# A change to a kernel

A Trainium2 kernel in raw Bass. Each change is traced through the code before it is run; then its result is given, and at the end why.

## The inputs

The reference program's inputs, by name, type and shape:

~~~text
L0_attn_x: float32 [4, 2048, 512]
L0_attn_wq: float32 [512, 512]
L0_attn_wk: float32 [512, 512]
L0_attn_wv: float32 [512, 512]
L0_attn_wo: float32 [512, 512]
L0_ffn_Wq: float32 [512, 512]
L0_ffn_bq: float32 [512]
L0_ffn_Wk: float32 [512, 512]
L0_ffn_bk: float32 [512]
L0_ffn_Wv: float32 [512, 512]
L0_ffn_bv: float32 [512]
L0_ffn_Wp: float32 [512, 512]
L0_ffn_bp: float32 [512]
L0_ffn_Wr: float32 [15, 512]
L0_ffn_br: float32 [15]
L0_ffn_Ws: float32 [2, 512]
L0_ffn_bs: float32 [2]
L0_ffn_temperature: float32 [16, 1, 1]
L0_ffn_query_embedding: float32 [16, 1, 32]
~~~

## The kernel

This version passes the check below. Parts that the changes do not touch are left out, as marked.

~~~python
from contextlib import ExitStack
import concourse.bass as bass
from concourse import mybir
F32 = mybir.dt.float32
F16 = mybir.dt.float16
BF16 = mybir.dt.bfloat16
I32 = mybir.dt.int32
ALU = mybir.AluOpType
ACT = mybir.ActivationFunctionType
AX = mybir.AxisListType
P = 128
B, S, D, H, HD = 4, 2048, 512, 16, 32
HG = P // HD
NG = H // HG
KC = D // P
NIG = B * NG
TT = S // P
NT = B * TT
BT = 4
BN = BT * P
NB = S // BN
QN = 512
NQ = S // QN
NBLK = NIG * NB
W6 = 6 * P
Q_, K_, V_, LQ_, LK_, LV_ = range(6)
NR, NS = 15, 2
NL = NR + NS
# ... lines 29 to 31 left out
NFIN = 5
# ... lines 33 to 44 left out
FIRST, LAST = -NB, NBLK
# ... lines 46 to 49 left out
def prepared(s):
    n = s + NB
    return n if 0 <= n < NBLK else None
def trailing(s):
    p = s + NB - 1
    return p if 0 <= p < NBLK else None
def ended(s):
    return s - 1 if attends(s - 1) else None
# ... lines 58 to 81 stand in the diff
    whi_d, wlo_d = scratch("whi_scratch", [NG, P, 6 * BN]), scratch("wlo_scratch", [NG, P, 6 * BN])
    xhi_d, xlo_d = scratch("xhi_scratch", [NT, P, KC * P]), scratch("xlo_scratch", [NT, P, KC * P])
    ohi_d, olo_d = scratch("ohi_scratch", [NT, P, NG, P]), scratch("olo_scratch", [NT, P, NG, P])
    hhi_d, hlo_d = scratch("hhi_scratch", [NT, P, NG, P]), scratch("hlo_scratch", [NT, P, NG, P])
    rden_d, rdl_d, rq_d = (nc.dram_tensor(name, [HG, BT * P], F32, kind="Internal").ap()
                           for name in ("rden_scratch", "rdl_scratch", "rq_scratch"))
    with ExitStack() as ctx:
# ... lines 89 to 99 left out
        def sb(name, shape, dt=F32):
            off = cursor[0]
            cursor[0] += size(shape, dt)
            return at(name, shape, dt, off)
# ... lines 104 to 109 left out
        bp, bg = sb("bp", [P, D]), sb("bg", [P, NL])
# ... lines 111 to 117 left out
        s_o, s_g, u_o, u_h, u_g = (sb(n, [P, 1]) for n in ("s_o", "s_g", "u_o", "u_h", "u_g"))
# ... lines 119 to 126 left out
        w_hi, w_lo = sb("w_hi", [P, 6, KC, P], F16), sb("w_lo", [P, 6, KC, P], F16)
        x_hi, x_lo = ([sb(f"{n}{i}", [P, BT, KC, P], F16) for i in range(2)] for n in ("x_hi", "x_lo"))
        fin = [sb(f"fin{i}", [P, 2, KC, P], F16) for i in range(NFIN)]
        y = [sb(f"y{i}", [P, D]) for i in range(2)]
# ... lines 131 to 137 stand in the diff
        mrow = sb("mrow", [P, S], F16)
        mone = sb("mone", [P, P], F16)
# ... lines 140 to 148 left out
        hm, rden, rden_c = sb("hm", [P, QN]), sb("rden", [P, QN]), sb("rden_c", [HG * BT, P])
        h_hi, h_lo = sb("h_hi", [P, QN], F16), sb("h_lo", [P, QN], F16)
        qb, sq = sb("qb", [P, BN]), sb("sq", [P, BN])
        rq_c, rq = sb("rq_c", [HG * BT, P]), sb("rq", [P, BN])
# ... lines 153 to 160 left out
        rdl_c, rdl, o1 = sb("rdl_c", [HG * BT, P]), sb("rdl", [P, BN]), sb("o1", [P, BN])
# ... lines 162 to 180 left out
        OUT = 4
        X1, X0, X2 = bank[5], bank[6], bank[7]
# ... lines 183 to 189 left out
        den_out, den_in, rden_out, rden_in, dl_out, dl_in, rdl_out, rdl_in, rq_out, rq_in = (
            sem(n) for n in ("den_out", "den_in", "rden_out", "rden_in", "dl_out", "dl_in", "rdl_out", "rdl_in", "rq_out", "rq_in"))
        settled, pool_const, dve_const, act_const, pool_pow = (
            sem(n) for n in ("settled", "pool_const", "dve_const", "act_const", "pool_pow"))
# ... lines 194 to 202 left out
        k_proj, khi_done, klo_done, ksq_done, kmax_mm, kmax_red = (
            sem(n) for n in ("k_proj", "khi_done", "klo_done", "ksq_done", "kmax_mm", "kmax_red"))
        q_proj, qb_done, ssq_mm, ss_kept, rn_done, rns_done, rq_mm, rq_kept, qs_done, qhi_done, qlo_done = (
            sem(n) for n in ("q_proj", "qb_done", "ssq_mm", "ss_kept", "rn_done", "rns_done", "rq_mm", "rq_kept", "qs_done",
                             "qhi_done", "qlo_done"))
        v_proj, v_kept = sem("v_proj"), sem("v_kept")
        kmx1_ready, bound_turned, bound_dve, flag_ready = (
            sem(n) for n in ("kmx1_ready", "bound_turned", "bound_dve", "flag_ready"))
        ql_proj, kl_proj, ql_part, kl_part, phq_done, phk_done, phk_turned, pk_kept = (
            sem(n) for n in ("ql_proj", "kl_proj", "ql_part", "kl_part", "phq_done", "phk_done", "phk_turned", "pk_kept"))
        scan_done, pz_ready, dl_mm, dl_kept, rdl_done = (sem(n) for n in ("scan_done", "pz_ready", "dl_mm", "dl_kept", "rdl_done"))
        at_done, am_ready, kv_done, kv_kept, state_ready, num_done, num_kept, o1_ready, ohi_done, olo_done = (
            sem(n) for n in ("at_done", "am_ready", "kv_done", "kv_kept", "state_ready", "num_done", "num_kept", "o1_ready", "ohi_done",
                             "olo_done"))
        scan_staged, scan_scored, scan_max, scan_turned, scan_row, scan_dve = (
            sem(n) for n in ("scan_staged", "scan_scored", "scan_max", "scan_turned", "scan_row", "scan_dve"))
        scored, exped, weighted, summed, out_kept, den_done, den_kept, rden_done, hm_done, hhi_done, hlo_done = (
            sem(n) for n in ("scored", "exped", "weighted", "summed", "out_kept", "den_done", "den_kept", "rden_done", "hm_done",
                             "hhi_done", "hlo_done"))
        fin_used, lg_kept, gate_z, gate_exp, gain_ready, f_dve, y_biased, yo_done, y_done = (
            sem(n) for n in ("fin_used", "lg_kept", "gate_z", "gate_exp", "gain_ready", "f_dve", "y_biased", "yo_done", "y_done"))
# ... lines 224 to 234 left out
        def _(sp):
# ... lines 236 to 253 left out
            def load_x(t):
                if t >= 2:
                    sp.wait_ge(x_turned, t - 1)
                sp.dma_start(x_in[t % 2][:], x_d[t // TT, token_rows(t), :]).then_inc(xt_loaded[t % 2], 16)
            def store_x(t):
                sp.wait_ge(xhi_kept, t + 1)
                sp.dma_start(xhi_d[t], xt_hi[t % 2][:].rearrange("p k n -> p (k n)")).then_inc(xt_stored[t % 2], 16)
                sp.wait_ge(xlo_kept, t + 1)
                sp.dma_start(xlo_d[t], xt_lo[t % 2][:].rearrange("p k n -> p (k n)")).then_inc(xt_stored[t % 2], 16)
            def load_block(n):
                first = (n // (NB * NG) * NB + n % NB) * BT
                for i in range(2):
                    sp.wait_ge(xt_stored[i], (first + BT) // 2 * 32)
                if n >= 2:
                    sp.wait_ge(ql_proj, n - 1)
                for tile, src in ((x_hi, xhi_d), (x_lo, xlo_d)):
                    sp.dma_start(tile[n % 2][:].rearrange("p t k n -> p t (k n)"),
                                 src[first:first + BT].rearrange("t p e -> p t e")).then_inc(xb_loaded[n % 2], 16)
            def load_weights(g, *mats):
                for a in mats:
                    sp.dma_start(w_hi[:, a].rearrange("p k n -> p (k n)"), whi_d[g, :, a * BN:(a + 1) * BN]).then_inc(w_loaded[a], 16)
                    sp.dma_start(w_lo[:, a].rearrange("p k n -> p (k n)"), wlo_d[g, :, a * BN:(a + 1) * BN]).then_inc(w_loaded[a], 16)
# ... lines 276 to 278 left out
            def store_o(n):
                sp.wait_ge(ohi_done, n + 1)
                sp.dma_start(ohi_d[block_tiles(n)].rearrange("t p n -> p t n"), o_hi[:].rearrange("p (t n) -> p t n", t=BT)
                             ).then_inc(o_stored, 16)
                sp.wait_ge(olo_done, n + 1)
                sp.dma_start(olo_d[block_tiles(n)].rearrange("t p n -> p t n"), o_lo[:].rearrange("p (t n) -> p t n", t=BT)
                             ).then_inc(o_stored, 16)
            def store_h_hi(m):
                sp.wait_ge(hhi_done, m + 1)
                sp.dma_start(hhi_d[block_tiles(m)].rearrange("t p n -> p t n"), h_hi[:].rearrange("p (t n) -> p t n", t=BT)
                             ).then_inc(h_stored, 16)
            def store_h_lo(m):
                sp.wait_ge(hlo_done, m + 1)
                sp.dma_start(hlo_d[block_tiles(m)].rearrange("t p n -> p t n"), h_lo[:].rearrange("p (t n) -> p t n", t=BT)
                             ).then_inc(h_stored, 16)
# ... lines 294 to 303 left out
            def load_y(t):
                if t >= 2:
                    sp.wait_ge(y_stored[t % 2], t // 2 * 16)
                sp.dma_start(y[t % 2][:], x_d[t // TT, token_rows(t), :]).then_inc(y_loaded[t % 2], 16)
            def store_y(t):
                sp.wait_ge(y_done, t + 1)
                sp.dma_start(out_d[t // TT, token_rows(t), :], y[t % 2][:]).then_inc(y_stored[t % 2], 16)
# ... lines 311 to 325 left out
            def pack(dst, scratch_d, src, out_sem, in_sem, i):
                sp.dma_start(scratch_d, src[::HD, :]).then_inc(out_sem, 16)
                sp.wait_ge(out_sem, (i + 1) * 16)
                sp.dma_start(dst[:], scratch_d.rearrange("h (t n) -> (h t) n", t=BT)).then_inc(in_sem, 16)
            def spread(dst, scratch_d, src, out_sem, in_sem, i, used):
                sp.dma_start(scratch_d.rearrange("h (t n) -> (h t) n", t=BT), src).then_inc(out_sem, 16)
# ... lines 332 to 405 stand in the diff
                sp.wait_ge(xt_stored[i], NT // 2 * 32)
            sp.wait_ge(o_stored, NBLK * 32)
            sp.wait_ge(h_stored, NBLK * 32)
        @block.gpsimd
        def _(pool):
# ... lines 411 to 437 left out
            def add_bias(t):
                pool.wait_ge(y_loaded[t % 2], (t // 2 + 1) * 16)
                g_.tensor_tensor(y[t % 2][:], y[t % 2][:], bp[:], ALU.add).then_inc(y_biased, 1)
            for t in range(TT):
# ... lines 442 to 456 stand in the diff
            s_ = nc.scalar
            act.wait_ge(temp_neg, 1)
            s_.activation(tnt[:], tnt[:], ACT.Exp).then_inc(act_const, 1)
            act.wait_ge(temp_one, 1)
            s_.activation(tnt[:], tnt[:], ACT.Ln).then_inc(act_const, 1)
            for g in range(NG):
                act.wait_ge(wraw_in[g], 16)
                act.wait_ge(n2_done, g)
                s_.activation(wsq[:], w_raw[g][:], ACT.Square).then_inc(wsq_ready, 1)
            act.wait_ge(wop_in, 16)
            act.wait_ge(const_in, N_CONST)
            for i in range(2):
                act.wait_ge(n2_done, NG + i)
                for k in range(2):
                    ins = s_.activation(wsq_flat[:, k * 2 * D:(k + 1) * 2 * D].rearrange("p (a n) -> p a n", a=2),
# ... lines 472 to 506 left out
            def split_q(n):
                g = n // NB % NG
                act.wait_ge(qs_done, n + 1)
                s_.activation(q_hi[n % NRING][:], qb[:], ACT.Identity, bias=c2[:, g:g + 1]).then_inc(qhi_done, 1)
# ... lines 511 to 554 left out
            def keep_out(m):
                act.wait_ge(weighted, (m + 1) * TT)
                act.wait_ge(hlo_done, m)
                s_.activation(hm[:], bank[OUT], ACT.Copy).then_inc(out_kept, 1)
            def keep_den(m):
                act.wait_ge(den_done, m + 1)
                act.wait_ge(hm_done, m)
                s_.activation(rden[:], X2, ACT.Copy).then_inc(den_kept, 1)
            def split_h(m):
                g = m // NB % NG
                act.wait_ge(hm_done, m + 1)
                act.wait_ge(h_stored, m * 32)
                s_.activation(h_hi[:], hm[:], ACT.Identity, bias=bvs[:, g:g + 1]).then_inc(hhi_done, 1)
# ... lines 568 to 582 left out
            def gate_exps(f):
                act.wait_ge(gate_z, f + 1)
                s_.activation(z[:], z[:], ACT.Exp).then_inc(gate_exp, 1)
            def step(s, wide):
                n, p, mp, t = prepared(s), trailing(s), ended(s), norm_tile(s)
                for kt in range(TT):
# ... lines 589 to 616 left out
                    if kt == 8 and n is not None:
                        phi_parts(X0, (kl_proj, n + 1), kl_part, (phq_done, n))
                    if kt == 9 and mp is not None:
                        split_h(mp)
                    if kt == 10 and n is not None:
# ... lines 622 to 644 stand in the diff
                            with act.Fori(0, BT) as j:
                                act.wait_ge(scan_scored, ig * SCANS + h * TT + q * BT + j + 1)
                                act.sem_inc(settled, 1)
                                for i, src in enumerate((q_hi[r], q_lo[r])):
                                    ins = s_.activation(scan_q[rows32(h), i, :], src[rows32(h), bass.ds(j * P, P)], ACT.Copy)
                                ins.then_inc(scan_staged, 1)
                    for s in range(ig * NQ, (ig + 1) * NQ):
                        step(s, True)
                with act.Else():
# ... lines 654 to 661 stand in the diff
            t_ = nc.tensor
            pe.wait_ge(pool_const, POOL_CONST)
            for g in range(NG):
                pe.wait_ge(wsq_ready, g + 1)
                for a in range(2):
                    for k in range(KC):
                        last = t_.matmul(bank[2 * g + a][:, 0:3 * P], ones[:], wsq[:, k, a * 3 * P:(a + 1) * 3 * P],
                                         start=(k == 0), stop=(k == KC - 1))
                last.then_inc(n2_done, 1)
            pe.wait_ge(n2_kept, NG)
            for i in range(2):
                pe.wait_ge(wsq_ready, NG + i + 1)
                for k in range(2):
                    for a in range(2):
                        last = t_.matmul(bank[4 + a], ones[:], wsq_flat[:, (2 * k + a) * D:(2 * k + a + 1) * D],
# ... lines 677 to 716 left out
            def total(m):
                pe.wait_ge(summed, (m + 1) * N_ADDS)
                for h in range(HG):
                    last = t_.matmul(X2[rows32(h), :], ones_v[:], acc[:, h, :], start=True, stop=True)
                last.then_inc(den_done, 1)
# ... lines 722 to 752 left out
            def numerators(p):
                for j in range(BT):
# ... lines 755 to 757 left out
                    for h in range(HG):
                        last = t_.matmul(X1[rows32(h), cols128(j)], vl[:, j, rows32(h)], am[:, h, j, :], start=False, stop=True,
                                         skip_group_check=True)
                last.then_inc(num_done, 1)
            def turn_r(n):
                pe.wait_ge(rns_done, n + 1)
                t_.transpose(X1[0:HG * BT, 0:P], rns[:].rearrange("p h t -> p (h t)"), ident[:]).then_inc(rq_mm, 1)
            def sum_k(n):
                pe.wait_ge(ksq_done, n + 1)
                t_.matmul(X1[0:HG, :], headmask_b[:], ksq[:], start=True, stop=True).then_inc(kmax_mm, 1)
            def turn_phk(n):
                pe.wait_ge(phk_done, n + 1)
# ... lines 770 to 783 stand in the diff
                    pe.wait_ge(fin_loaded[u % NFIN], (u // NFIN + 1) * 32)
                    for k in range(KC):
                        for i, w in ((0, wg_hi), (0, wg_lo), (1, wg_hi)):
                            last = t_.matmul(bk[:, j * NL:(j + 1) * NL], fin[u % NFIN][:, i, k, :], w[:, k, :],
                                             start=(k == 0 and i == 0 and w is wg_hi), stop=(k == KC - 1 and i == 1))
                    last.then_inc(fin_used, 1)
            def score(m, kt, wide):
# ... lines 791 to 794 left out
                for kk, qq in ((kh, qh), (kh, ql), (kl, qh)):
                    for h in range(HG):
                        last = t_.matmul(bank[h], kk[rows32(h), cols128(kt)], qq[rows32(h), :], start=(kk is kh and qq is qh),
# ... lines 798 to 803 left out
            def weigh(m, kt):
                i = m * TT + kt
                pe.wait_ge(exped, 2 * i + 2)
                if kt == 0:
                    pe.wait_ge(out_kept, m)
                for h in range(HG):
                    last = t_.matmul(bank[OUT][rows32(h), :], v[m // NB % 2][:, kt, rows32(h)], prob[i % 3][:, h, :],
                                     start=(kt == 0), stop=(kt == TT - 1))
                last.then_inc(weighted, 1)
            def step(s, wide):
                n, p, mp, t = prepared(s), trailing(s), ended(s), norm_tile(s)
                for kt in range(TT):
# ... lines 816 to 822 left out
                    if kt == 0 and n is not None:
                        pe.wait_ge(dl_kept, n)
                        query(n)
                    if kt == 1:
# ... lines 827 to 834 stand in the diff
                            pe.wait_ge(den_kept, mp + 1)
                        sum_q(n)
                        key(n)
                    if kt == 3 and p is not None:
                        pe.wait_ge(am_ready, 2 * p + 2)
                        pe.wait_ge(dl_kept, p + 1)
# ... lines 841 to 868 left out
                    if kt == 8 and n is not None:
                        project(X0, LK_, n, (2, 3)).then_inc(kl_proj, 1)
                        if n % NB == NB - 1:
                            pe.wait_ge(rq_kept, n + 1)
                            pe.wait_ge(kmx1_ready, n // NB + 1)
                            t_.transpose(X1[0:1, 0:HG], kmx1[:], ident[0:HG, 0:HG]).then_inc(bound_turned, 1)
                    if kt == 9 and n is not None:
                        pe.wait_ge(w_loaded[LQ_], (n // NB + 1) * 32)
# ... lines 877 to 881 left out
                    if kt == 10 and n is not None:
                        project(X2, LQ_, n, (2, 3)).then_inc(ql_proj, 1)
                    if kt == 11:
                        if n is not None:
                            pe.wait_ge(rq_kept, n + 1)
# ... lines 887 to 893 stand in the diff
                    if kt == 12 and out_tile(s) is not None:
                        if n is not None:
                            pe.wait_ge(ql_part, n + 1)
                        if mp is not None:
# ... lines 898 to 903 stand in the diff
                        pe.wait_ge(ql_part, n + 1)
                        if out_tile(s) is not None:
                            pe.wait_ge(yo_done, out_tile(s) + 1)
                        if gate_block(s) is not None:
# ... lines 908 to 917 stand in the diff
                        pe.wait_ge(am_ready, 2 * n + 1)
                        key_query(n, 1)
                        pe.wait_ge(kv_kept, n + 1)
                        if out_tile(s) is not None:
# ... lines 922 to 935 stand in the diff
                        with pe.Fori(0, TT) as r:
                            pe.wait_ge(scan_staged, ig * SCANS + h * TT + r + 2)
                            pe.wait_ge(scan_row, ig * SCANS + h * TT + r + 1)
                            for i in range(4):
                                keys = slice(i * 512, (i + 1) * 512)
                                kh, kl = k_hi[ig % 2], k_lo[ig % 2]
                                for kk, qi in ((kh, 0), (kh, 1), (kl, 0)):
                                    last = t_.matmul(bank[i], scan_q[rows32(h), qi, :], kk[rows32(h), keys],
                                                     start=(kk is kh and qi == 0), stop=(kk is kl))
                            last.then_inc(scan_scored, 1)
                            pe.wait_ge(scan_max, ig * SCANS + h * TT + r + 2)
                            t_.transpose(X1[:, 0:P], scan_m[:], ident[:]).then_inc(scan_turned, 1)
                    pe.wait_ge(scan_row, (ig + 1) * SCANS + 1)
                    for s in range(ig * NQ, (ig + 1) * NQ):
                        step(s, True)
                with pe.Else():
                    pe.sem_inc(scan_scored, SCANS)
# ... lines 953 to 971 stand in the diff
            def linker(sem_):
                count = [0]
                def link(ins):
                    count[0] += 1
                    ins.then_inc(sem_, 1)
# ... lines 977 to 1158 left out
            def split_q(n):
                g = n // NB % NG
                dve.wait_ge(qs_done, n + 1)
                dve.wait_ge(qhi_done, n + 1)
                v_.scalar_tensor_tensor(q_lo[n % NRING][:], qb[:], c2[:, g:g + 1], q_hi[n % NRING][:], ALU.add, ALU.subtract
                                        ).then_inc(qlo_done, 1)
# ... lines 1165 to 1196 left out
            def weigh_z(p):
                dve.wait_ge(phq_done, p + 1)
                v_.tensor_tensor(zc[:], zc[:], phqT[:], ALU.mult).then_inc(pz_ready, 1)
# ... lines 1200 to 1225 left out
            def add_up(m, kt):
                i = m * TT + kt
                dve.wait_ge(exped, 2 * i + 2)
                if kt == 1:
                    dve.wait_ge(den_done, m)
                    v_.tensor_tensor(acc[:], prob[(i - 1) % 3][:], prob[i % 3][:], ALU.add).then_inc(summed, 1)
                else:
                    dve.wait_ge(summed, m * N_ADDS + kt - 1)
                    v_.tensor_tensor(acc[:], acc[:], prob[i % 3][:], ALU.add).then_inc(summed, 1)
            def invert_den(m):
                dve.wait_ge(den_in, (m + 1) * 16)
                v_.reciprocal(rden_c[:], rden_c[:]).then_inc(rden_done, 1)
            def divide_h(m):
                dve.wait_ge(rden_in, (m + 1) * 16)
                dve.wait_ge(out_kept, m + 1)
                v_.tensor_tensor(hm[:], hm[:], rden[:], ALU.mult).then_inc(hm_done, 1)
            def split_h(m):
                g = m // NB % NG
                dve.wait_ge(hhi_done, m + 1)
                dve.wait_ge(h_stored, m * 32)
                v_.scalar_tensor_tensor(h_lo[:], hm[:], bvs[:, g:g + 1], h_hi[:], ALU.add, ALU.subtract).then_inc(hlo_done, 1)
# ... lines 1247 to 1262 stand in the diff
                    ins = v_.max(top8[:, j, :], lg[:, j, 0:NR])
                fl(ins)
                fl(v_.tensor_reduce(smax[:], lg[:, :, NR:NL], AX.X, ALU.max))
                v_.tensor_tensor(z[:, :, 0:NR], lg[:, :, 0:NR], top8[:, :, 0:1].broadcast_to([P, BT, NR]), ALU.subtract)
# ... lines 1267 to 1269 left out
            def gate_gains(f):
# ... lines 1271 to 1275 left out
                fl(v_.tensor_tensor(share[:, :, 0:NS], z[:, :, NR:NL], zrec[:, :, 1:2].broadcast_to([P, BT, NS]), ALU.mult))
                v_.tensor_tensor(share[:, :, 2], share[:, :, 0], share[:, :, 1], ALU.add)
                fl(v_.tensor_tensor(share[:, :, 3], zsum[:, :, 2], zrec[:, :, 0], ALU.mult))
# ... lines 1279 to 1285 stand in the diff
                for kt in range(TT):
                    if kt == 0 and p is not None:
                        mask(p, 1)
                    if kt == 0 and mp is not None:
# ... lines 1290 to 1306 left out
                        phi_k(n)
                    if kt == 10 and n is not None and n % NB == NB - 1 and n < NBLK - 1:
# ... lines 1309 to 1319 stand in the diff
                        mask(n, 0)
                        states(n)
                    if kt == 15 and out_tile(s) is not None:
                        add_h(out_tile(s))
                    if attends(s) and kt >= 2:
                        add_up(s, kt - 1)
# ... lines 1326 to 1333 stand in the diff
                        invert_den(mp)
                    if kt == 6 and n is not None and n % NB == NB - 1:
# ... lines 1336 to 1348 left out
                    if kt == 12 and mp is not None:
                        split_h(mp)
                    if kt == 13 and n is not None:
# ... lines 1352 to 1364 stand in the diff
                            i = ig * SCANS + h * TT + r
                            dve.wait_ge(scan_scored, i + 2)
                            v_.tensor_reduce(rowmax[:], ps[:, 0:4, :], AX.XY, ALU.max).then_inc(scan_dve, 1)
                            dve.wait_ge(scan_dve, i * SCAN_STEPS + 2)
                            v_.tensor_scalar(row32[:], rowmax[:], -1.0 / CROW, shift_c[:, g:g + 1], ALU.mult, ALU.add).then_inc(scan_dve, 1)
# ... lines 1370 to 1375 left out
                            dve.sem_inc(settled, 1)
                            v_.tensor_copy(mrow[h * HD:h * HD + 2, bass.ds(r * P, P)], X1[0:2, 0:P]).then_inc(scan_row, 1)
                with dve.Else():
                    dve.sem_inc(scan_dve, SCAN_STEPS * SCANS)
                    dve.sem_inc(scan_max, SCANS)
# ... lines 1381 to 1393 stand in the diff
    from concourse import mybir as mb
    from concourse.bass_utils import run_bass_kernel_spmd
# ... lines 1396 to 1418 left out
~~~

## The check

Each version is built for the chip and then run in the instruction-level simulator with its race detector on. The run must end, and the outputs must be finite and agree with the reference within bounds. A version can fail by a data race, a semaphore race, a deadlock, NaN or inf, wrong values, a read of memory that it has not written, or a refusal by the build. The simulator fills memory that was never written with NaN and refuses most reads of bytes that still belong to an earlier tile. The race detector takes semaphore waits and drains, with what follows from them, as order. Queue order serves between TensorE's matmuls and transposes, except in the row-tile case below; on another engine it does not order a compute instruction's write after an earlier compute instruction's read, whatever the distance. It also counts as data races, when nothing orders them, two engines on one PSUM bank and 32-partition quadrant, reads included; two matmuls from different row tiles of one tiling mode into one bank and quadrant; and two Pool instructions in which different Q7 cores both read or both write the same 16 partitions, the cores being counted from each operand's start partition. A wait on an engine's compute instruction covers its earlier compute instructions. Most reads of SBUF or PSUM bytes last written under another tensor's name are refused, padding included.

## Change 1, to the kernel above

~~~diff
--- before.py
+++ after.py
@@ -58,24 +58,41 @@
 def norm_tile(s):
     t = TT + s - FIRST
     return t if s >= FIRST and t < NT else None
-N_SPREAD = (B - 1) * NB
+LIGHT = LAST - NB
+LATE = {LIGHT: (4, 8, 12), LIGHT + 1: (4,), LIGHT + 2: (4, 8, 12), LIGHT + 3: (4, 8, 12)}
+N_FIRST = LIGHT - NB * NB
+N_GATED = (B - 1) * NB
+def n_out(s):
+    if s <= LIGHT:
+        return max(s - NB * NB, 0)
+    return N_FIRST + sum(len(LATE[i]) for i in range(LIGHT, min(s, LAST)))
+def out_tiles(s):
+    if LIGHT <= s < LAST:
+        return [(n_out(s) + i, slot) for i, slot in enumerate(LATE[s])]
+    return [(n_out(s), 12)] if n_out(s + 1) > n_out(s) else []
+def out_tile(s):
+    return n_out(s) if s < LIGHT and n_out(s + 1) > n_out(s) else None
 def gate_block(s):
+    if LIGHT + 2 <= s < LAST:
+        return N_GATED + s - LIGHT - 2
     f = (s + 1) // NB - NB
-    return f if (s + 1) % NB == 0 and 0 <= f < N_SPREAD else None
-def out_tile(s):
-    t = s - NB * NB
-    return t if 0 <= t < N_SPREAD * BT else None
+    return f if (s + 1) % NB == 0 and 0 <= f < N_GATED else None
+def gate_slot(s):
+    return 11 if s < LIGHT else 3
+def n_gated(s):
+    return sum(gate_block(i) is not None for i in range(FIRST, min(s, LAST)))
 USES = []
 for s_ in range(FIRST, LAST):
     if gate_block(s_) is not None:
         USES += [("g", gate_block(s_) * BT + j) for j in range(BT)]
-    if out_tile(s_) is not None:
-        USES += [("o", out_tile(s_)), ("h", out_tile(s_))]
-for f_ in range(N_SPREAD, B * NB):
-    USES += [("g", f_ * BT + j) for j in range(BT)]
-    for j_ in range(BT):
-        USES += [("o", f_ * BT + j_), ("h", f_ * BT + j_)]
+    for t_, _ in out_tiles(s_):
+        USES += [("o", t_), ("h", t_)]
+for t_ in range(n_out(LAST), NT):
+    if t_ % BT == 0 and t_ // BT >= n_gated(LAST):
+        USES += [("g", t_ + j) for j in range(BT)]
+    USES += [("o", t_), ("h", t_)]
 USE_AT = {use: i for i, use in enumerate(USES)}
+REST = range(n_out(LAST), NT)
 def build(nc, x_d, w6_d, wop_d, wg_d, bqkv_d, bp_d, bg_d, temp_d, qe_d, out_d):
     def scratch(name, shape):
         return nc.dram_tensor(name, shape, F16, kind="Internal").ap()
@@ -131,7 +148,7 @@
         NZ = NL + TOP
         lg, top8, smax = sb("lg", [P, BT, NL]), sb("top8", [P, BT, 8]), sb("smax", [P, BT, 1])
         z, zsum, zrec = sb("z", [P, BT, NZ]), sb("zsum", [P, BT, 3]), sb("zrec", [P, BT, 2])
-        share, gain, gain_h = sb("share", [P, BT, 4]), sb("gain", [P, BT]), sb("gain_h", [P, BT])
+        share, gain, gain_h = sb("share", [P, BT, 4]), sb("gain", [P, BT]), sb("gain_h", [P, 2, BT])
         ss, rn, rns = sb("ss", [P, BT * HG]), sb("rn", [P, BT * HG]), sb("rns", [P, HG, BT])
         kmx, kmx1, bound4, bound1 = sb("kmx", [HG, NB]), sb("kmx1", [HG, 1]), sb("bound4", [1, HG]), sb("bound1", [1, 1])
         flag = sb("flag", [1, 1], I32)
@@ -332,74 +349,107 @@
                 sp.wait_ge(out_sem, (i + 1) * 16)
                 sp.wait_ge(used, i)
                 sp.dma_start(dst[:], scratch_d.unsqueeze(1).broadcast_to([HG, HD, BT * P])).then_inc(in_sem, 16)
-            for s in range(FIRST, LAST + 1):
-                n, p, mp, t = prepared(s), trailing(s), ended(s), norm_tile(s)
+            for s in range(FIRST, LAST):
+                n, p, mp, t, o, f = prepared(s), trailing(s), ended(s), norm_tile(s), out_tile(s), gate_block(s)
                 more = n is not None and n % NB == NB - 1 and n < NBLK - 1
                 g = (n // NB + 1) % NG if more else None
-                if out_tile(s - 1) is not None:
-                    store_y(out_tile(s - 1))
-                if n is not None and n + 1 < NBLK:
-                    load_block(n + 1)
-                if gate_block(s) is not None:
+                for kt in range(TT):
+                    if kt == 0:
+                        if p is not None:
+                            sp.wait_ge(dl_kept, p + 1)
+                            pack(rdl_c, rdl_d, rdl, dl_out, dl_in, p)
+                        if f is not None:
+                            for j in range(BT):
+                                load_use("g", f * BT + j)
+                        if o is not None:
+                            load_use("o", o)
+                        if more:
+                            sp.wait_ge(q_proj, n + 1)
+                            load_weights(g, Q_)
+                    if kt == 2:
+                        if mp is not None:
+                            sp.wait_ge(den_kept, mp + 1)
+                            pack(rden_c, rden_d, rden, den_out, den_in, mp)
+                        if p is not None:
+                            sp.wait_ge(rdl_done, p + 1)
+                            spread(rdl, rdl_d, rdl_c[:], rdl_out, rdl_in, p, o1_ready)
+                    if kt == 3:
+                        if n_out(s) > n_out(s - 1):
+                            store_y(n_out(s) - 1)
+                        if o is not None:
+                            load_y(o)
+                        if more:
+                            sp.wait_ge(k_proj, n + 1)
+                            load_weights(g, K_)
+                        if n is not None and n + 1 < NBLK:
+                            load_block(n + 1)
+                        if o is not None and f is None:
+                            load_use("h", o)
+                        if t is not None and t + 1 < NT:
+                            load_x(t + 1)
+                    if kt == 5 and mp is not None:
+                        sp.wait_ge(rden_done, mp + 1)
+                        spread(rden, rden_d, rden_c[:], rden_out, rden_in, mp, hm_done)
+                    if kt == 7:
+                        if t is not None:
+                            store_x(t)
+                        if p is not None:
+                            store_o(p)
+                        if more:
+                            sp.wait_ge(v_proj, 2 * n + 2)
+                            load_weights(g, V_, LV_)
+                    if kt == 8:
+                        if n is not None:
+                            sp.wait_ge(rq_kept, n + 1)
+                            spread(rq, rq_d, rq_c[:], rq_out, rq_in, n, qs_done)
+                        if more:
+                            sp.wait_ge(kl_proj, n + 1)
+                            load_weights(g, LK_)
+                    if kt == 11:
+                        if o is not None and f is not None:
+                            load_use("h", o)
+                        if more:
+                            sp.wait_ge(ql_proj, n + 1)
+                            load_weights(g, LQ_)
+                    if kt == 12 and mp is not None:
+                        store_h_hi(mp)
+                        store_h_lo(mp)
+                    if s >= LIGHT:
+                        for to, slot in out_tiles(s):
+                            if kt == slot + 5:
+                                store_y(to)
+                            if kt == slot - 3:
+                                load_y(to)
+                                load_use("o", to)
+                            if kt == slot - 1:
+                                load_use("h", to)
+            r = REST[0]
+            load_y(r)
+            load_use("o", r)
+            load_use("h", r)
+            load_use("o", r + 1)
+            load_use("h", r + 1)
+            store_y(r - 1)
+            load_y(r + 1)
+            load_use("g", r + 2)
+            sp.wait_ge(den_kept, NBLK)
+            pack(rden_c, rden_d, rden, den_out, den_in, NBLK - 1)
+            load_use("g", r + 3)
+            load_use("g", r + 4)
+            sp.wait_ge(rden_done, NBLK)
+            spread(rden, rden_d, rden_c[:], rden_out, rden_in, NBLK - 1, hm_done)
+            load_use("g", r + 5)
+            store_h_hi(NBLK - 1)
+            store_h_lo(NBLK - 1)
+            for t in range(r + 2, NT):
+                if t % BT == 0 and t > r + 2:
                     for j in range(BT):
-                        load_use("g", gate_block(s) * BT + j)
-                if out_tile(s) is not None:
-                    load_y(out_tile(s))
-                if p is not None:
-                    sp.wait_ge(dl_kept, p + 1)
-                    pack(rdl_c, rdl_d, rdl, dl_out, dl_in, p)
-                if out_tile(s) is not None:
-                    load_use("o", out_tile(s))
-                if more:
-                    sp.wait_ge(q_proj, n + 1)
-                    load_weights(g, Q_)
-                if mp is not None:
-                    sp.wait_ge(den_kept, mp + 1)
-                    pack(rden_c, rden_d, rden, den_out, den_in, mp)
-                if p is not None:
-                    sp.wait_ge(rdl_done, p + 1)
-                    spread(rdl, rdl_d, rdl_c[:], rdl_out, rdl_in, p, o1_ready)
-                if out_tile(s) is not None and gate_block(s) is None:
-                    load_use("h", out_tile(s))
-                if t is not None and t + 1 < NT:
-                    load_x(t + 1)
-                if more:
-                    sp.wait_ge(k_proj, n + 1)
-                    load_weights(g, K_)
-                if mp is not None:
-                    sp.wait_ge(rden_done, mp + 1)
-                    spread(rden, rden_d, rden_c[:], rden_out, rden_in, mp, hm_done)
-                if t is not None:
-                    store_x(t)
-                if p is not None:
-                    store_o(p)
-                if more:
-                    sp.wait_ge(v_proj, 2 * n + 2)
-                    load_weights(g, V_, LV_)
-                if n is not None:
-                    sp.wait_ge(rq_kept, n + 1)
-                    spread(rq, rq_d, rq_c[:], rq_out, rq_in, n, qs_done)
-                if more:
-                    sp.wait_ge(kl_proj, n + 1)
-                    load_weights(g, LK_)
-                if out_tile(s) is not None and gate_block(s) is not None:
-                    load_use("h", out_tile(s))
-                if more:
-                    sp.wait_ge(ql_proj, n + 1)
-                    load_weights(g, LQ_)
-                if mp is not None:
-                    store_h_hi(mp)
-                    store_h_lo(mp)
-            for f in range(N_SPREAD, B * NB):
-                for j in range(BT):
-                    load_use("g", f * BT + j)
-                for j in range(BT):
-                    t = f * BT + j
-                    load_use("o", t)
-                    load_use("h", t)
-                    load_y(t)
-                    if t > N_SPREAD * BT:
-                        store_y(t - 1)
+                        load_use("g", t + j)
+                load_use("o", t)
+                load_use("h", t)
+                store_y(t - 2)
+                load_y(t)
+            store_y(NT - 2)
             store_y(NT - 1)
             for i in range(2):
                 sp.wait_ge(y_stored[i], NT // 2 * 16)
@@ -442,15 +492,15 @@
                 rstd_of(t)
             for s in range(FIRST, LAST + 1):
                 n, t = prepared(s), norm_tile(s)
-                if out_tile(s) is not None:
-                    add_bias(out_tile(s))
+                for to, _ in out_tiles(s):
+                    add_bias(to)
                 if t is not None:
                     rstd_of(t)
                 if n is not None:
                     pool.wait_ge(ss_kept, n + 1)
                     pool.wait_ge(rns_done, n)
                     g_.tensor_tensor(rn[:], ss[:], minus_half[:], ALU.pow).then_inc(rn_done, 1)
-            for t in range(N_SPREAD * BT, NT):
+            for t in REST:
                 add_bias(t)
         @block.scalar
         def _(act):
@@ -622,23 +672,24 @@
                         phi_parts(X2, (ql_proj, n + 1), ql_part, (phk_done, n + 1))
                     if kt == 11 and n is not None:
                         keep_pk(n)
-                    if kt == 12:
-                        if n is not None:
-                            split_q(n)
-                        if gate_block(s) is not None:
-                            gate_exps(gate_block(s))
+                    if kt == 12 and n is not None:
+                        split_q(n)
+                    if kt == gate_slot(s) + 1 and gate_block(s) is not None:
+                        gate_exps(gate_block(s))
+                    if kt == 12 and n is not None and n % NB == NB - 1:
+                        act.wait_ge(flag_ready, n // NB + 1)
+                        act.sem_inc(settled, 1)
+                        act.reg_load(wide_reg, flag[0:1, 0:1])
                     if kt == 13 and n is not None:
                         keep_kv(n)
                     if kt == 15 and n is not None:
                         keep_dl(n)
             act.wait_ge(setup_done, 1)
+            wide_reg = act.alloc_register("wide_act")
             for s in range(FIRST, 0):
                 step(s, False)
             for ig in range(NIG):
-                act.wait_ge(flag_ready, ig + 1)
-                act.sem_inc(settled, 1)
-                wide = act.value_load(flag[0:1, 0:1], min_val=0, max_val=1)
-                with act.If(wide):
+                with act.If(wide_reg):
                     for h in range(HG):
                         for q in range(NQ):
                             r = (ig * NQ + q) % NRING
@@ -654,8 +705,10 @@
                     act.sem_inc(scan_staged, SCANS)
                     for s in range(ig * NQ, (ig + 1) * NQ):
                         step(s, False)
-            step(LAST, False)
-            for f in range(N_SPREAD, B * NB):
+            keep_out(NBLK - 1)
+            keep_den(NBLK - 1)
+            split_h(NBLK - 1)
+            for f in range(n_gated(LAST), B * NB):
                 gate_exps(f)
         @block.tensor
         def _(pe):
@@ -770,14 +823,15 @@
                 for j in range(BT):
                     last = t_.transpose(X1[:, cols128(j)], phkT[:, cols128(j)], ident[:])
                 last.then_inc(phk_turned, 1)
-            def branch(dst, use, a):
+            def branch(dst, use, a, ks=range(KC)):
                 u = USE_AT[use]
                 pe.wait_ge(fin_loaded[u % NFIN], (u // NFIN + 1) * 32)
-                for k in range(KC):
+                for k in ks:
                     for i, w in ((0, wop_hi), (0, wop_lo), (1, wop_hi)):
                         last = t_.matmul(dst, fin[u % NFIN][:, i, k, :], w[:, a, k, :], start=(k == 0 and i == 0 and w is wop_hi),
                                          stop=(k == KC - 1 and i == 1))
-                last.then_inc(fin_used, 1)
+                if ks[-1] == KC - 1:
+                    last.then_inc(fin_used, 1)
             def gates(f, bk):
                 for j in range(BT):
                     u = USE_AT["g", f * BT + j]
@@ -827,8 +881,8 @@
                         if p is not None:
                             pe.wait_ge(am_ready, 2 * p + 2)
                         if mp is not None:
-                            if out_tile(s - 1) is not None:
-                                pe.wait_ge(yo_done, out_tile(s - 1) + 1)
+                            pe.wait_ge(yo_done, min(n_out(s), N_FIRST))
+                            pe.wait_ge(lg_kept, n_gated(s))
                             total(mp)
                     if kt == 2 and n is not None:
                         if mp is not None:
@@ -887,7 +941,9 @@
                             if n % NB == NB - 1:
                                 pe.wait_ge(flag_ready, n // NB + 1)
                             turn_phk(n)
-                        if gate_block(s) is not None:
+                            pe.sem_inc(settled, 1)
+                            pe.reg_load(wide_reg, flag[0:1, 0:1])
+                        if out_tile(s) is not None and gate_block(s) is not None:
                             pe.wait_ge(kl_part, n + 1)
                             pe.wait_ge(crow_ready, min(n // NB + 2, NIG))
                             gates(gate_block(s), X0)
@@ -898,6 +954,19 @@
                             pe.wait_ge(den_kept, mp + 1)
                         pe.wait_ge(yo_done, out_tile(s))
                         branch(X2, ("o", out_tile(s)), 0)
+                    if s >= LIGHT:
+                        if kt == gate_slot(s) and gate_block(s) is not None:
+                            pe.wait_ge(den_kept, mp + 1)
+                            gates(gate_block(s), X2)
+                        for to, slot in out_tiles(s):
+                            if kt in (slot, slot + 1):
+                                pe.wait_ge(yo_done, to)
+                                branch(X0, ("o", to), 0, (0, 1) if kt == slot else (2, 3))
+                            if kt in (slot + 2, slot + 3):
+                                if p is not None:
+                                    pe.wait_ge(num_kept, p + 1)
+                                pe.wait_ge(y_done, to)
+                                branch(X1, ("h", to), 1, (0, 1) if kt == slot + 2 else (2, 3))
                     if kt == 13 and n is not None:
                         key_values(n)
                         pe.wait_ge(phq_done, n + 1)
@@ -908,10 +977,7 @@
                             pe.wait_ge(lg_kept, gate_block(s) + 1)
                         key_query(n, 0)
                     if kt == 14 and out_tile(s) is not None:
-                        if n is not None:
-                            pe.wait_ge(kv_kept, n + 1)
-                        elif p is not None:
-                            pe.wait_ge(num_kept, p + 1)
+                        pe.wait_ge(kv_kept, n + 1)
                         pe.wait_ge(y_done, out_tile(s))
                         branch(X1, ("h", out_tile(s)), 1)
                     if kt == 15 and n is not None:
@@ -922,14 +988,12 @@
                             pe.wait_ge(y_done, out_tile(s) + 1)
                         linear_den(n)
             mean_k(0)
+            wide_reg = pe.alloc_register("wide_pe")
             for s in range(FIRST, 0):
                 step(s, False)
             for ig in range(NIG):
-                pe.wait_ge(flag_ready, ig + 1)
-                pe.sem_inc(settled, 1)
-                wide = pe.value_load(flag[0:1, 0:1], min_val=0, max_val=1)
                 pe.wait_ge(qlo_done, (ig + 1) * NB)
-                with pe.If(wide):
+                with pe.If(wide_reg):
                     pe.wait_ge(exped, ig * NQ * TT * 2)
                     pe.wait_ge(dl_kept, (ig + 1) * NB)
                     for h in range(HG):
@@ -953,19 +1017,19 @@
                     pe.sem_inc(scan_turned, SCANS)
                     for s in range(ig * NQ, (ig + 1) * NQ):
                         step(s, False)
-            step(LAST, False)
-            pe.wait_ge(den_kept, NBLK)
-            pe.wait_ge(y_done, N_SPREAD * BT)
-            pe.wait_ge(am_ready, 2 * NBLK)
-            for f in range(N_SPREAD, B * NB):
-                pe.wait_ge(lg_kept, f)
-                gates(f, X0)
-                for j in range(BT):
-                    t = f * BT + j
-                    pe.wait_ge(yo_done, t)
-                    branch(X2, ("o", t), 0)
-                    pe.wait_ge(y_done, t)
-                    branch(X1, ("h", t), 1)
+            weigh(NBLK - 1, TT - 1)
+            for t in REST:
+                if t % BT == 0 and t // BT >= n_gated(LAST):
+                    pe.wait_ge(den_kept, NBLK)
+                    pe.wait_ge(lg_kept, t // BT)
+                    gates(t // BT, X2)
+                pe.wait_ge(yo_done, t)
+                branch(X0, ("o", t), 0)
+                if t == REST[0]:
+                    pe.wait_ge(lg_kept, n_gated(LAST))
+                    total(NBLK - 1)
+                pe.wait_ge(y_done, t)
+                branch(X1, ("h", t), 1)
         @block.vector
         def _(dve):
             v_ = nc.vector
@@ -1247,16 +1311,16 @@
             def add_o(t):
                 dve.wait_ge(fin_used, USE_AT["o", t] + 1)
                 dve.wait_ge(y_biased, t + 1)
-                v_.scalar_tensor_tensor(y[t % 2][:], X2, u_o[:, 0:1], y[t % 2][:], ALU.mult, ALU.add).then_inc(yo_done, 1)
+                v_.scalar_tensor_tensor(y[t % 2][:], X2 if t < N_FIRST else X0, u_o[:, 0:1], y[t % 2][:], ALU.mult, ALU.add).then_inc(yo_done, 1)
             def add_h(t):
                 dve.wait_ge(fin_used, USE_AT["h", t] + 1)
                 dve.wait_ge(yo_done, t + 1)
-                v_.scalar_tensor_tensor(y[t % 2][:], X1, gain_h[:, t % BT:t % BT + 1], y[t % 2][:], ALU.mult, ALU.add
+                v_.scalar_tensor_tensor(y[t % 2][:], X1, gain_h[:, t // BT % 2, t % BT:t % BT + 1], y[t % 2][:], ALU.mult, ALU.add
                                         ).then_inc(y_done, 1)
             def gate_logits(f):
                 dve.wait_ge(fin_used, USE_AT["g", f * BT + BT - 1] + 1)
                 for j in range(BT):
-                    ins = v_.scalar_tensor_tensor(lg[:, j, :], X0[:, j * NL:(j + 1) * NL], u_g[:, 0:1], bg[:], ALU.mult, ALU.add)
+                    ins = v_.scalar_tensor_tensor(lg[:, j, :], (X0 if f < N_GATED else X2)[:, j * NL:(j + 1) * NL], u_g[:, 0:1], bg[:], ALU.mult, ALU.add)
                 ins.then_inc(lg_kept, 1)
                 dve.wait_ge(lg_kept, f + 1)
                 for j in range(BT):
@@ -1279,7 +1343,7 @@
                 fl(v_.tensor_tensor(share[:, :, 2], share[:, :, 2], share[:, :, 0], ALU.mult))
                 fl(v_.scalar_tensor_tensor(share[:, :, 3], share[:, :, 3], 2.0 * TOP, share[:, :, 1], ALU.mult, ALU.mult))
                 fl(v_.scalar_tensor_tensor(gain[:], share[:, :, 2], 2.0, share[:, :, 3], ALU.mult, ALU.add))
-                v_.tensor_scalar(gain_h[:], gain[:], u_h[:, 0:1], None, ALU.mult).then_inc(gain_ready, 1)
+                v_.tensor_scalar(gain_h[:, f % 2, :], gain[:], u_h[:, 0:1], None, ALU.mult).then_inc(gain_ready, 1)
                 dve.wait_ge(gain_ready, f + 1)
             def step(s):
                 n, p, mp, t = prepared(s), trailing(s), ended(s), norm_tile(s)
@@ -1309,11 +1373,10 @@
                         shift_k(n // NB + 1)
                     if kt == 11 and n is not None:
                         phi_q(n)
-                    if kt == 12:
-                        if gate_block(s) is not None:
-                            gate_logits(gate_block(s))
-                        if n is not None:
-                            weigh_z(n)
+                    if kt == gate_slot(s) + 1 and gate_block(s) is not None:
+                        gate_logits(gate_block(s))
+                    if kt == 12 and n is not None:
+                        weigh_z(n)
                     if kt == 13 and out_tile(s) is not None:
                         add_o(out_tile(s))
                     if kt == 14 and n is not None:
@@ -1326,8 +1389,18 @@
                     if kt == 3:
                         if t is not None:
                             normalise(t)
-                        if gate_block(s - 1) is not None:
-                            gate_gains(gate_block(s - 1))
+                    if kt == gate_slot(s) + 2 and gate_block(s) is not None:
+                        gate_gains(gate_block(s))
+                    if s >= LIGHT:
+                        for to, slot in out_tiles(s):
+                            if kt == slot + 1:
+                                add_o(to)
+                            if kt == slot + 3:
+                                add_h(to)
+                    if kt == 12 and n is not None and n % NB == NB - 1:
+                        dve.wait_ge(flag_ready, n // NB + 1)
+                        dve.sem_inc(settled, 1)
+                        dve.reg_load(wide_reg, flag[0:1, 0:1])
                     if kt == 4 and n is not None:
                         scale_rn(n)
                     if kt == 5 and mp is not None:
@@ -1352,13 +1425,11 @@
                         split_q(n)
             v_.memset(kvm[:], 0.0).then_inc(kvm_cleared, 1)
             shift_k(0)
+            wide_reg = dve.alloc_register("wide_dve")
             for s in range(FIRST, 0):
                 step(s)
             for ig in range(NIG):
-                dve.wait_ge(flag_ready, ig + 1)
-                dve.sem_inc(settled, 1)
-                wide = dve.value_load(flag[0:1, 0:1], min_val=0, max_val=1)
-                with dve.If(wide):
+                with dve.If(wide_reg):
                     g = ig % NG
                     for h in range(HG):
                         with dve.Fori(0, TT) as r:
@@ -1381,13 +1452,21 @@
                     dve.sem_inc(scan_row, SCANS)
                 for s in range(ig * NQ, (ig + 1) * NQ):
                     step(s)
-            step(LAST)
-            for f in range(N_SPREAD, B * NB):
-                gate_logits(f)
-                gate_gains(f)
-                for j in range(BT):
-                    add_o(f * BT + j)
-                    add_h(f * BT + j)
+            add_up(NBLK - 1, TT - 1)
+            r = REST[0]
+            add_o(r)
+            add_h(r)
+            invert_den(NBLK - 1)
+            add_o(r + 1)
+            add_h(r + 1)
+            divide_h(NBLK - 1)
+            split_h(NBLK - 1)
+            for t in range(r + 2, NT):
+                if t % BT == 0:
+                    gate_logits(t // BT)
+                    gate_gains(t // BT)
+                add_o(t)
+                add_h(t)
 def kernel(**inputs):
     import numpy as np
     import concourse.bacc as bacc
~~~

### Trace

1. The diff in order.
   - Schedule: LIGHT, LATE, N_FIRST, N_GATED, `n_out`, `out_tiles`, `out_tile`, `gate_block`, `gate_slot`, `n_gated`, USES, REST.
   - `gain_h` grows to [P, 2, BT].
   - SP: the step body is spread over kt, late tiles get slot-based loads and stores, and the tail is rewritten (fin slots, y[0..1], y_loaded, y_stored, den/rden).
   - Pool: `add_bias` follows `out_tiles` and REST.
   - ACT: gate exps move by slot, the flag goes to a register at kt 12, and the tail is explicit.
   - PE: `branch` takes `ks`, the waits before `total` change, there is a reg_load at kt 11, late gates go to X2, late o to X0 and late h to X1, and the tail is rewritten.
   - DVE: matching bank choices, `gain_h` by parity, a reg_load at kt 12, and a new tail.

2. Constants. NG = 4, NIG = 16, NB = 4, BT = 4, TT = 16, NT = 64, NBLK = 64. So FIRST = -4, LAST = 64, LIGHT = 60, N_FIRST = 44 and N_GATED = 12. `n_out`: 0 at s=16, 1 at 17, 44 at 60, 47 at 61, 48 at 62, 51 at 63, 54 at 64. REST is 54..63. Late tiles: s=60 has 44, 45, 46; s=61 has 47; s=62 has 48, 49, 50; s=63 has 51, 52, 53. Every tile is consumed once.

3. Gates. Is every block gated once? s=15 gives 0, s=19 gives 1, s=59 gives 11, s=62 gives 12 and s=63 gives 13. `n_gated(64)` = 14. The tail gates 14 at t=56 and 15 at t=60. `out_tile(15)` is None, since n_out(16) = 0, and block 0 belongs to s=15. The new PE condition `out_tile(s) is not None and gate_block(s) is not None` therefore needs a check at s=15: `n_out(15)` = 0 and `n_out(16)` = max(0, 0) = 0, so it would be skipped if gate_block(15) were set. gate_block(15) is computed as (15+1)//4 - 4 = 0, and (15+1) % 4 = 0.

4. Step 3 raises a serious question: are block 0's gates issued anywhere on PE? At s=15 `out_tile(15)`: the first test is s < LIGHT, true; `n_out(16) > n_out(15)` is 0 > 0, false; so None. The other PE site in `step` is under `if s >= LIGHT`, and the tail gates only 14 and 15. So `gates(0, X0)` is never traced. DVE at s=15, kt = gate_slot+1 = 12, runs `gate_logits(0)`, which waits for `fin_used` at USE_AT["g", 3] + 1 = 4. USES begins with ("g",0)..("g",3), since s=15 comes before any output tile.

5. Can anything else raise `fin_used` to 4? Its increments are in `gates` and `branch`. The first `branch` is at s=16, kt 12, for ("o",0) with u=4. PE must first pass step 15 kt 13 and later. There, under n = 19, PE at kt 13 or 14 has `if gate_block(s) is not None: ... pe.wait_ge(lg_kept, gate_block(s) + 1)`, that is lg_kept >= 1. `lg_kept` is raised only by `gate_logits`, on DVE, which waits for fin_used >= 4. fin_used is 0. PE waits for DVE and DVE waits for PE.

6. The rest of the cycle. SP at s=15 loads g 0..3 into slots 0..3, which does not touch `fin_used`. ACT at kt 12 or 13 waits for `gate_z`, written after DVE's logits. So nobody advances: a hang at step 15, before any output tile. Even without the PE wait, the second `total` wait, `pe.wait_ge(lg_kept, n_gated(s))` at s=16, needs 1 and closes the same circle.

7. SP store counts in the late steps. `if kt == slot + 5: store_y(to)` at s=61, slot 4, stores tile 47 at kt 9. At s=62, kt 3, `if n_out(s) > n_out(s - 1): store_y(n_out(s) - 1)` has 48 > 47 and stores 47 again. Tiles 46 and 50 (slot 12, kt 17 never reached) are stored only by the kt 3 line. Between the two stores of 47 no SP wait names y_stored[1] at 384, and y_stored[1] ends at 33 * 16. This is a fault, but it lies at s=62, after the hang.

8. PE flag load. `pe.sem_inc(settled, 1)` and `pe.reg_load` stand at `turn_phk`'s indent, outside `if n % NB == NB - 1`, so PE reads `flag` already at n=0, with no wait on flag_ready. The value is overwritten by the load at n=3, which does follow the wait, and the branch uses that one. Whether an earlier write of `flag` exists lies in left-out lines. The harm of a discarded register value is doubtful.

9. `gain_h` by parity: block f writes half f % 2, `add_h(t)` reads t // BT % 2; tiles 51 (block 12, half 0) and 52 (block 13, half 1) are distinct. `gain_h` grows by 16 bytes. Closed. Late banks: gates in X2 at kt 3 with `den_kept` awaited, DVE reads X2 for f >= 12; o in X0 for t >= 44 on both sides. These agree.

10. Weighing. The missing gates of block 0 are certain on every schedule and stop PE and DVE at s=15. The duplicate store of tile 47 would be a second fault, but only at s=62. The early flag read is harmless to the result unless the unwritten bytes are refused. The forecast is that the run stops, with DVE waiting for fin_used >= 4 and PE for lg_kept >= 1.

Verdict before the run: it deadlocks (chance of passing: 3 in 100).

### Result

The version deadlocked.

~~~text
DeadlockException: Deadlock detected!
simulate(): machine quiescent with 55 timeline(s) still parked — deadlock:
  core 0 I-105773: parked on SemWait { wait: SyncWait { sync_type: semaphore, id: 238, ant_name: Some("fin_used"), wait_mode: sem_ge_imm, wait_value: Some(4), wait_reg: None }, receive_overhead_ns: 7 }
  core 0 I-11107: parked on SemWait { wait: SyncWait { sync_type: semaphore, id: 240, ant_name: Some("gate_z"), wait_mode: sem_ge_imm, wait_value: Some(1), wait_reg: None }, receive_overhead_ns: 8 }
  core 0 I-1235: parked on SemWait { wait: SyncWait { sync_type: semaphore, id: 237, ant_name: Some("hlo_done"), wait_mode: sem_ge_imm, wait_value: Some(15), wait_reg: None }, receive_overhead_ns: 0 }
[cut]
~~~

## Trying a fix

Steps 4 and 5 found it: `fin_used` parks at 4 because `gates(0, X0)` is never traced at s=15, and ACT's `gate_z` wait for 1 follows. `hlo_done` at 15 matches block 14, ended at s=15. Steps 7 and 8 add the second store and the unguarded flag load.

~~~diff
--- before.py
+++ after.py
@@ -375,5 +375,5 @@
                             spread(rdl, rdl_d, rdl_c[:], rdl_out, rdl_in, p, o1_ready)
                     if kt == 3:
-                        if n_out(s) > n_out(s - 1):
+                        if n_out(s) > n_out(s - 1) and (s <= LIGHT or LATE[s - 1][-1] + 5 >= TT):
                             store_y(n_out(s) - 1)
                         if o is not None:
@@ -941,8 +941,8 @@
                             if n % NB == NB - 1:
                                 pe.wait_ge(flag_ready, n // NB + 1)
+                                pe.sem_inc(settled, 1)
+                                pe.reg_load(wide_reg, flag[0:1, 0:1])
                             turn_phk(n)
-                            pe.sem_inc(settled, 1)
-                            pe.reg_load(wide_reg, flag[0:1, 0:1])
-                        if out_tile(s) is not None and gate_block(s) is not None:
+                        if s < LIGHT and gate_block(s) is not None:
                             pe.wait_ge(kl_part, n + 1)
                             pe.wait_ge(crow_ready, min(n // NB + 2, NIG))
~~~

PE now issues blocks 0 to 11 at kt 11, and blocks 12 and 13 stay with the late branch, so `fin_used` reaches 4 at s=15. Tile 47 is stored once, which makes 32 stores per `y_stored`; tiles 46 and 50 keep their kt 3 store. The flag is read only after `flag_ready`. The remaining risk lies in the late steps and the tail, which the failing run never reached, above all where left-out waits decide the order. Chance of passing: 77 in 100.

The patched version passed the check.

The run confirms that the deadlock is gone; the patched version was not run on a chip. The patch cures the fault and keeps the change's new schedule of output work. PE loses only the flag loads whose values were overwritten, with the `settled` increments beside them. The three edits ran together, so the run does not prove that the store edit or the flag edit was needed.

## Why change 1 failed

The rule comes from the code: a wait needs enough traced increments, so the engine that issues the matmuls must take every block for which another engine waits. Before the change PE, ACT and DVE all went by `gate_block(s) is not None` alone, and this protected block 0. A chip would hang too; the Trainium skill's page on debugging hangs names unsatisfiable semaphore waits as a cause.

The trace in hindsight. The forecast made before the run was right. Steps 3 to 5 decided it, from the empty output slot at s = 15 to the circle of two waits.

Step 7's second fault, tile 47 stored again at s = 62, was never reached by the failing run. The recount holds: 48 > 47. The patched version lacks it, because `LATE[61][-1] + 5` is 9, below TT.

Step 8's PE flag read at n = 0 is also gone, since the load moved under `n % NB == NB - 1`. The failing run passed s = -4 and still reached the deadlock at s = 15; the printed part of the message names no refusal or race on `flag`. The step rested on left-out lines about who writes `flag` first. Step 5 left open the exact kt of the `lg_kept` wait; the printed lines put it in PE's kt 13 branch. The printed part of the message shows DVE's wait on `fin_used` and ACT's on `gate_z`, but not PE's on `lg_kept`, so that half of the circle rests on the code.

To carry over. When a guard on an issuing engine gains a second condition, compare it with the guard of the engine that waits at every step, above all at the first and last step of each schedule. Here block 0's gates fall one step before the first output tile.
